# A change to a kernel

A Trainium2 kernel in raw Bass. Each change is traced through the code before it is run; then its result is given, and at the end why.

## The inputs

From the reference program:

~~~python
kernel_name = 'mk_vit_tower_cls_d1_tok_img1024_r4_3e3c8e'
~~~

The reference program's inputs, by name, type and shape:

~~~text
x: float32 [16, 3, 96, 96]
cls_tok: float32 [1, 1, 256]
L0_tok_W: float32 [768, 256]
L0_attn_slope_rate: float32 [8, 1, 1]
L0_attn_qkvu_w: float32 [1024, 256]
L0_attn_qkvu_b: float32 [1024]
L0_attn_out_w: float32 [256, 256]
L0_attn_out_b: float32 [256]
L0_attn_theta: float32 [8, 1, 32]
L0_ffn_w1: float32 [1024, 256]
L0_ffn_b1: float32 [1024]
L0_ffn_w2: float32 [256, 1024]
L0_ffn_b2: float32 [256]
~~~

## The kernel

This version passes the check below. Parts that the changes do not touch are left out, as marked.

~~~python
from contextlib import ExitStack
import concourse.bass as bass
from concourse import mybir
F32 = mybir.dt.float32
F32R = mybir.dt.float32r
BF16 = mybir.dt.bfloat16
ALU = mybir.AluOpType
ACT = mybir.ActivationFunctionType
AX_X = mybir.AxisListType.X
P = 128
B = 16
IMG, PATCH, CH = 96, 16, 3
GRID = IMG // PATCH
N = GRID * GRID + 1
T = B * N
TT = (T + P - 1) // P
TP = TT * P
TX = (B - 2) * N + P
D = 256
KD = D // P
KF = CH * PATCH * PATCH // P
H, DH = 8, 32
F = 1024
FT = F // P
HB = B // 2
HN = HB * N
PAIRS = HB // 2
QP = 2
QUARTERS = 2 * PAIRS // QP
QN = 2 * QP * N
TILE_QUARTER = [(min(P * (i + 1), T) - 1) // QN for i in range(TT)]
NA = H // 2
LN_EPS, RMS_EPS, Q_EPS = 1e-5, 1e-6, 1e-8
MAGIC = 1.5 * 2.0 ** 23
TWO_PI = (6.28125, 1.9350051879882812e-3, 3.0198e-07)
PI_SAFE = 3.1415925
C_QKVU, C_B1, C_B2, C_THETA = 0, 4 * KD, 4 * KD + FT, 5 * KD + FT
N_COLS = 6 * KD + FT
R_SLOPE, R_VB, R_OB, R_CLS = 0, H, H + D, H + 2 * D
N_ROW = H + 3 * D
S_ID, S_RAMP, S_TRIL, S_CLS = 0, P, P + N, P + 2 * N
N_CONST = P + 2 * N + TT
CONSTS = 12
W_CHUNKS = 3
ACC_BANKS, ACC_BANKS_LATE = (0, 1, 4, 5, 6, 7), (0, 1)
B_TR, B_OUT, B_SCORE = 2, 2, 4
FFN1_BANK = [4, 0, 6, 2]
def tok(i):
    return min(P, T - P * i)
def vit_block(nc, patches, w_tok, w_qkvu, w_out, w1, w2, cols, row, consts, out):
    ctx = ExitStack()
    with ctx:
        def sb(name, shape, dt=F32):
            return ctx.enter_context(nc.sbuf_tensor(name, shape, dt))
        def sem(name):
            return ctx.enter_context(nc.semaphore(name))
# ... lines 57 to 85 left out
        rotT = sb("rotT", [P, 2, NA, T])
# ... lines 87 to 92 left out
        wo = sb("wo", [P, KD, D])
        hb = sb("hb", [P, TT, D])
        rms = sb("rms", [P, TT])
        rrms = sb("rrms", [P, TT])
        w1s = sb("w1s", [P, FT, D])
        w1q = sb("w1q", [P, FT, D], BF16)
        w2s = sb("w2s", [P, KD, F])
        w2q = sb("w2q", [P, KD, F], BF16)
        wmax = sb("wmax", [P, FT + KD])
        wscale = sb("wscale", [P, FT + KD])
        winv = sb("winv", [P, FT + KD])
        mxh = sb("mxh", [P, TT])
        mx1 = sb("mx1", [P, TT])
        gm = sb("gm", [P, 2, 2])
        sc = sb("sc", [P, 2, 2])
        hmx = sb("hmx", [P, FT])
        deq = sb("deq", [P, 4, FT + KD])
        q1 = sb("q1", [P, KD, T], BF16)
        stats2 = sb("stats2", [P, TT, 6])
        mv2 = sb("mv2", [P, TT, 2])
        veps2 = sb("veps2", [P, TT])
        rstd2 = sb("rstd2", [P, TT])
        h2, xn2 = sb("h2", [P, TT, D]), xn
        wT = wq[:, :, :].rearrange("p k f -> p (k f)").bitcast(BF16)
        w1T = wT[:, 0:KD * F].rearrange("p (k f) -> p k f", k=KD)
        w2T = wT[:, KD * F:2 * KD * F].rearrange("p (t d) -> p t d", t=FT)
        xflat = xraw[:, :, :, :].rearrange("p a b c -> p (a b c)")
        xh = xflat[:, 0:2 * KD * T].rearrange("p (s t) -> p s t", t=T)
        hT = rotT[:, :, :, :].rearrange("p a b t -> p (a b) t")
        q2 = rot[:, :, :, :, :].rearrange("p a b c t -> p (a b c t)").bitcast(BF16).rearrange("p (f t) -> p f t", t=T)
        res = y
        ps = ctx.enter_context(nc.psum_tensor("ps", [P, 8, 512], F32))
# ... lines 125 to 137 left out
        acc_read_dve, acc_read_act = sem("acc_read_dve"), sem("acc_read_act")
# ... lines 139 to 141 left out
        v_odd_in = [sem(f"v_odd_in{hf}") for hf in range(2)]
        rot_done = sem("rot_done")
        rotT_in = [[sem(f"rotT_in{x}{hf}") for hf in range(2)] for x in range(2)]
        score_done, em_done, pv_done = sem("score_done"), sem("em_done"), sem("pv_done")
        y_done, sq_done = sem("y_done"), sem("sq_done")
        hb_done = sem("hb_done")
        rrms_done = sem("rrms_done")
        ln2_stat, ln2_mv, ln2_veps, ln2_rstd = sem("ln2_stat"), sem("ln2_mv"), sem("ln2_veps"), sem("ln2_rstd")
        mxh_done, mx1_step = sem("mxh_done"), sem("mx1_step")
        xn2_done = sem("xn2_done")
        ident_done, wmax_done, wscale_done = sem("ident_done"), sem("wmax_done"), sem("wscale_done")
        deq_step = sem("deq_step")
        winv_done, wround_done, wquant_done = sem("winv_done"), sem("wround_done"), sem("wquant_done")
        mx_done, gmax_done, scale_step = sem("mx_done"), sem("gmax_done"), sem("scale_step")
        q1_round, q1_done = sem("q1_round"), sem("q1_done")
        ffn1_done, hT_done, hmax_done = sem("ffn1_done"), sem("hT_done"), sem("hmax_done")
        inv_done = sem("inv_done")
        deq1_done, deq2_done = sem("deq1_done"), sem("deq2_done")
        q2_round_act, q2_round_dve, q2_round_pool = sem("q2_round_act"), sem("q2_round_dve"), sem("q2_round_pool")
        q2_done = sem("q2_done")
        resb_done = sem("resb_done")
        ffn2_done, res_done, stored = sem("ffn2_done"), sem("res_done"), sem("stored")
        block = ctx.enter_context(nc.Block())
        acc_order = [("tok", i) for i in range(TT)]
        acc_order += [(x, 0, m) for x in "qk" for m in range(KD)]
        acc_order += [("v", 0, p) for p in range(PAIRS)] + [("q", 1, m) for m in range(KD)] + [("u", 0, 0)]
        n_early = len(acc_order)
        acc_order += [("u", 0, 1), ("k", 1, 0), ("k", 1, 1)] + [("v", 1, p) for p in range(PAIRS)] + [("ssq", 0)]
        acc_order += [("u", 1, m) for m in range(KD)] + [("out", 0), ("wT", 0), ("ssq", 1), ("out", 1), ("wT", 1)]
        acc_order += [("ln2", 0), ("wT", 2), ("ln2", 1), ("ssq", 2), ("out", 2)]
        n_late = len(acc_order)
        last_bank = {("wT", 3): 4, ("ssq", 3): 6, ("out", 3): 5, ("out", 4): 7,
                     ("ln2", 2): 0, ("ln2", 3): 2, ("ln2", 4): 3}
        acc_order += list(last_bank)
        by_act = ("q", "k", "u", "wT", "ln2")
        banks = [ACC_BANKS[n % 6] if n < n_early else ACC_BANKS_LATE[n % 2] if n < n_late else last_bank[what]
                 for n, what in enumerate(acc_order)]
        def acc_bank(*what):
            return banks[acc_order.index(what)]
        def acc_ready(*what):
            return acc_order.index(what) + 1
        def acc_read(n):
            act = acc_order[n][0] in by_act
            return (acc_read_act if act else acc_read_dve,
                    sum((a[0] in by_act) == act for a in acc_order[:n + 1]))
        def read_value(*what):
            return acc_read(acc_order.index(what))[1]
        def last_in_bank(bank, before):
            return max(n for n in range(before) if banks[n] == bank)
        def ssq_tiles(g):
            return range(g, g + 1) if g < 3 else range(3, TT)
        def quarter_view(ap, qt):
            return ap[:, :, qt * QN:(qt + 1) * QN].rearrange("q k (p e n) -> q k p e n", e=2, n=N)
        def rounding_f(ft):
            return ft % 2 == 1
        def rounding_pool(ft):
            return ft in (4, 6)
        @block.sync
        def _(sp):
            kc = KF // W_CHUNKS
            for c in range(W_CHUNKS):
                cut = slice(c * kc, (c + 1) * kc)
                sp.dma_start(wtok[:, cut, :], w_tok[:, cut, :]).then_inc(wtok_in[c], 16)
                sp.dma_start(xraw[:, 0, cut, :], patches[0][:, cut, :]).then_inc(x0_in[c], 16)
            for i in range(1, TT):
                sp.dma_start(xraw[:, i, :, :], patches[i]).then_inc(x_in[i], 16)
                if 1 < i < 2 + KD:
                    sp.dma_start(wq[:, i - 2, :], w_qkvu[:, i - 2, :]).then_inc(wq_in[i - 2], 16)
            sp.dma_start(w1s[:, :, :], w1).then_inc(w1_in, 16)
            sp.dma_start(wo[:, :, :], w_out).then_inc(wo_in, 16)
            sp.dma_start(w2s[:, :, :], w2).then_inc(w2_in, 16)
            for hf in range(2):
                for x in range(2):
                    sp.wait_ge(rot_done, 4 * hf + 2 * x + 2)
                    for c in range(2):
                        sp.dma_start(rotT[:, x, c::2, hf * HN:(hf + 1) * HN],
                                     rot[64 * c:64 * c + 64, x, :, :, :]).then_inc(rotT_in[x][hf], 16)
                sp.wait_ge(acc_read_dve, read_value("v", hf, PAIRS - 1))
                cut = slice(hf * PAIRS, (hf + 1) * PAIRS)
                sp.dma_start(v_odd[64:P, cut, :], v[N:N + 64, cut, :]).then_inc(v_odd_in[hf], 16)
            for m in range(KD):
                for hf in range(2):
                    cut = slice(hf * HN, (hf + 1) * HN)
                    sp.wait_ge(res_done, 2 * m + hf + 1)
                    sp.dma_start(out[m][:, cut], res[:, m, cut]).then_inc(stored, 16)
            sp.wait_ge(stored, 16 * 2 * KD)
        @block.gpsimd
        def _(pool):
            nc.gpsimd.memset(filler[:, :], 1.0).then_inc(filler_set, 1)
            pool.dma_start(vec[:, :], cols).then_inc(small_in, 16)
            pool.dma_start(cst[:, :], consts).then_inc(small_in, 16)
            pool.dma_start(rowb[:, :], row.partition_broadcast(P)).then_inc(row_in, 16)
            nc.gpsimd.memset(ones[:, :], 1.0).then_inc(consts_set, 1)
            nc.gpsimd.memset(magic[:, :], MAGIC).then_inc(consts_set, 1)
            nc.gpsimd.memset(minus_magic[:, :], -MAGIC).then_inc(consts_set, 1)
            nc.gpsimd.memset(half_pi[:, :], PI_SAFE / 2).then_inc(consts_set, 1)
            nc.gpsimd.memset(minus_half[:, :], -0.5).then_inc(consts_set, 1)
            nc.gpsimd.memset(mxh[:, TT - 1:TT], -3e38).then_inc(consts_set, 1)
            nc.gpsimd.memset(mv2[:, TT - 1, :], 0.0).then_inc(consts_set, 1)
            nc.gpsimd.memset(veps2[:, TT - 1:TT], 1.0).then_inc(consts_set, 1)
            for k in range(KD):
                nc.gpsimd.memset(sq[:, k, T:TP], 0.0).then_inc(consts_set, 1)
            for xt in (xT_hi, xT_lo):
                nc.gpsimd.memset(xt[:, :, T:TX].bitcast(F32), 0.0).then_inc(consts_set, 1)
            pool.wait_ge(consts_set, CONSTS)
            pool.wait_ge(row_in, 16)
            def inv_sqrt(dst, src, n):
                return nc.gpsimd.tensor_tensor(dst, src, minus_half[0:n, 0:dst.shape[1]], ALU.pow)
            def wq_low(c):
                k, cut = c // 2, slice(c % 2 * 2 * D, (c % 2 + 1) * 2 * D)
                pool.wait_ge(wq_hi_done, k + 1)
                nc.gpsimd.tensor_tensor(wq_lo[:, k, cut], wq[:, k, cut], wq_hi[:, k, cut].bitcast(F32),
                                        ALU.subtract).then_inc(wq_lo_pool, 1)
            for i in range(TT):
                pool.wait_ge(ln1_veps, i + 1)
                inv_sqrt(rstd[0:tok(i), i:i + 1], veps[0:tok(i), i:i + 1], tok(i)).then_inc(ln1_rstd, 1)
                if 1 <= i < 3:
                    wq_low(i - 1)
            for i in range(TT):
                pool.wait_ge(h_ready, i + 1)
                nc.gpsimd.tensor_tensor(hb[0:tok(i), i, :], h[0:tok(i), i, :], rowb[0:tok(i), R_OB:R_OB + D],
                                        ALU.add).then_inc(hb_done, 1)
            def scale_weights(a):
                pool.wait_ge(winv_done, a + 1)
                for j in range((0, FT)[a], (FT, FT + KD)[a]):
                    src = w1s[:, j, :] if a == 0 else w2s[:, j - FT, :]
                    nc.gpsimd.tensor_scalar(src, src, winv[:, j:j + 1], MAGIC, ALU.mult, ALU.add).then_inc(wround_done, 1)
            def rms_scale(g):
                tiles = ssq_tiles(g)
                pool.wait_ge(acc_read_dve, read_value("ssq", g))
                inv_sqrt(rrms[:, tiles.start:tiles.stop], rms[:, tiles.start:tiles.stop], P).then_inc(rrms_done, 1)
            def ln2_scale(lo, hi):
                pool.wait_ge(ln2_veps, hi)
                inv_sqrt(rstd2[:, lo:hi], veps2[:, lo:hi], P).then_inc(ln2_rstd, 1)
            scale_weights(0)
            scale_weights(1)
# ... lines 278 to 285 left out
            def largest(a):
                pool.wait_ge(mx_done, a + 1)
                nc.gpsimd.partition_all_reduce(gm[:, a, 1:2], gm[:, a, 0:1], P,
                                               bass.bass_isa.ReduceOp.max).then_inc(gmax_done, 1)
            deq_n = [0]
            def dequant(a):
                cut, b = ((slice(0, FT), vec[:, C_B1:C_B1 + FT]), (slice(FT, FT + KD), vec[:, C_B2:C_B2 + KD]))[a]
                def then(ins):
                    deq_n[0] += 1
                    ins.then_inc(deq_step, 1)
                    pool.wait_ge(deq_step, deq_n[0])
                pool.wait_ge(inv_done, a + 1)
                then(nc.gpsimd.tensor_scalar(deq[:, 0, cut], wscale[:, cut], sc[:, a, 0:1], None, ALU.mult))
                then(nc.gpsimd.tensor_scalar(deq[:, 1, cut], winv[:, cut], sc[:, a, 1:2], None, ALU.mult))
                then(nc.gpsimd.tensor_tensor(deq[:, 2, cut], b, deq[:, 1, cut], ALU.mult))
                then(nc.gpsimd.tensor_scalar(deq[:, 2, cut], deq[:, 2, cut], MAGIC, MAGIC, ALU.add, ALU.subtract))
                nc.gpsimd.tensor_tensor(deq[:, 3, cut], deq[:, 2, cut], deq[:, 0, cut], ALU.mult)\
                    .then_inc((deq1_done, deq2_done)[a], 1)
            largest(0)
            dequant(0)
            largest(1)
            pool.wait_ge(inv_done, 2)
            for ft in range(FT):
                if rounding_pool(ft):
                    nc.gpsimd.tensor_scalar(hT[:, ft, :], hT[:, ft, :], sc[:, 1, 1:2], MAGIC, ALU.mult,
                                            ALU.add).then_inc(q2_round_pool, 1)
            dequant(1)
        @block.scalar
        def _(act):
            def high(dst, src):
                return nc.scalar.activation(dst, src, ACT.Copy)
            def xT_high(i):
                act.wait_ge(xnT_done, i + 1)
                act.wait_ge(consts_set, CONSTS)
                high(xT_hi[:, :, P * i:P * i + tok(i)],
                     ps[:, B_TR + i % 2, 0:2 * P].rearrange("p (k t) -> p k t", k=KD)[:, :, 0:tok(i)])\
                    .then_inc(xT_hi_done, 1)
            nc.scalar.preload_act_table(ACT.Exp)
            act.wait_ge(consts_set, CONSTS)
            act.wait_ge(small_in, 32)
            act.wait_ge(row_in, 16)
            for hd in range(H):
                nc.scalar.activation(mask[:, hd % 2, hd // 2, :], cst[:, S_TRIL:S_TRIL + N], ACT.Exp,
                                     scale=rowb[:, R_SLOPE + hd:R_SLOPE + hd + 1]).then_inc(mask_done, 1)
            act.wait_ge(ang_ready, 1)
            nc.scalar.activation(trig[:, 0, :, :], ang[:, 2, :, :], ACT.Sin, bias=half_pi[:, :],
                                 scale=-1.0).then_inc(trig_done, 1)
            nc.scalar.activation(trig[:, 1, :, :], ang[:, 1, :, :], ACT.Sin).then_inc(trig_done, 1)
            def wq_high(k):
                act.wait_ge(wq_in[k], 16)
                high(wq_hi[:, k, :], wq[:, k, :]).then_inc(wq_hi_done, 1)
            wq_high(0)
# ... lines 338 to 341 left out
            def silu(x, hf, m):
                act.wait_ge(acc_filled, acc_ready("qk"[x], hf, m))
                if hf:
                    act.wait_ge(rot_done, 2 * (x + 1))
                col = C_QKVU + 2 * x + m
                nc.scalar.activation(act_qk[:, x, m, :], ps[:, acc_bank("qk"[x], hf, m), 0:HN], ACT.Silu,
                                     bias=vec[:, col:col + 1]).then_inc(acc_read_act, 1)
            def gate(hf):
                for m in range(KD):
                    act.wait_ge(acc_filled, acc_ready("u", hf, m))
                    col = C_QKVU + 3 * KD + m
                    nc.scalar.activation(u[:, m, hf * HN:(hf + 1) * HN], ps[:, acc_bank("u", hf, m), 0:HN], ACT.Identity,
                                         bias=vec[:, col:col + 1]).then_inc(acc_read_act, 1)
            def squares(qt):
                for e in range(2):
                    act.wait_ge(y_done, 2 * qt + e + 1)
                    nc.scalar.activation(quarter_view(sq, qt)[:, :, :, e, :],
                                         ps[:, B_OUT + e, 0:KD * QP * N].rearrange("q (k p n) -> q k p n", k=KD, n=N),
                                         ACT.Square).then_inc(sq_done, 1)
            def weights_round(a):
                src, dst = ((w1s, w1q), (w2s, w2q))[a]
                rows = (FT // 2, KD // 2)[a]
                for c in range(2):
                    act.wait_ge(wround_done, a * FT + (c + 1) * rows)
                    cut = slice(c * rows, (c + 1) * rows)
                    nc.scalar.activation(dst[:, cut, :], src[:, cut, :], ACT.Identity,
                                         bias=minus_magic[:, :]).then_inc(wquant_done, 1)
            def weights_T(j):
                act.wait_ge(acc_filled, acc_ready("wT", j))
                src = ps_bf[:, acc_bank("wT", j), :]
                if j < KD:
                    nc.scalar.activation(w1T[:, j, :], src, ACT.Copy).then_inc(acc_read_act, 1)
                else:
                    c = j - KD
                    nc.scalar.activation(w2T[:, 4 * c:4 * c + 4, :], src.rearrange("p (t d) -> p t d", d=D),
                                         ACT.Copy).then_inc(acc_read_act, 1)
            def xh_out(i):
                act.wait_ge(acc_filled, acc_ready("ln2", i))
                nc.scalar.activation(xh[:, :, P * i:P * i + tok(i)],
                                     ps[:, acc_bank("ln2", i), :].rearrange("p (s t) -> p s t", t=P)[:, :, 0:tok(i)],
                                     ACT.Copy).then_inc(acc_read_act, 1)
            silu(0, 0, 0)
            xT_high(3)
# ... lines 385 to 396 left out
            squares(1)
            gate(1)
            weights_T(0)
            weights_T(1)
            xh_out(0)
            squares(2)
            weights_T(2)
            xh_out(1)
            squares(3)
            weights_T(3)
            xh_out(2)
            xh_out(3)
            xh_out(4)
            act.wait_ge(deq1_done, 1)
            for ft in range(FT):
                act.wait_ge(ffn1_done, ft + 1)
                b0 = FFN1_BANK[ft % 4]
                nc.scalar.activation(hT[:, ft, :].rearrange("p (a t) -> p a t", a=2), ps[:, b0:b0 + 2, 0:HN], ACT.Relu,
                                     bias=deq[:, 3, ft:ft + 1], scale=deq[:, 0, ft:ft + 1]).then_inc(hT_done, 1)
            act.wait_ge(inv_done, 2)
            act.wait_ge(hmax_done, FT)
            for ft in range(FT):
                if rounding_f(ft):
                    nc.scalar.activation(hT[:, ft, :], hT[:, ft, :], ACT.Identity, bias=magic[:, :],
                                         scale=sc[:, 1, 1:2]).then_inc(q2_round_act, 1)
            act.wait_ge(deq2_done, 1)
            for m in range(KD):
                nc.scalar.activation(xh[:, KD + m, :], xh[:, KD + m, :], ACT.Identity,
                                     bias=deq[:, 3, FT + m:FT + m + 1]).then_inc(resb_done, 1)
        @block.vector
        def _(dve):
            V = nc.vector
            def low(dst, src, hi):
                return V.tensor_tensor(dst, src, hi.bitcast(F32), ALU.subtract)
            def ln1_stats(i):
                n = tok(i)
                dve.wait_ge(acc_filled, acc_ready("tok", i))
                V.scalar_tensor_tensor(out=h[0:n, i, :], in0=rowb[0:n, R_CLS:R_CLS + D],
                                       scalar=cst[0:n, S_CLS + i:S_CLS + i + 1], in1=ps[0:n, acc_bank("tok", i), 0:D],
                                       op0=ALU.mult, op1=ALU.add).then_inc(acc_read_dve, 1)
                dve.wait_ge(h_ready, i + 1)
                V.bn_stats(stats[0:n, i, :], h[0:n, i, :]).then_inc(ln1_stat, 1)
                dve.wait_ge(ln1_stat, i + 1)
                V.bn_aggr(mv[0:n, i, :], stats[0:n, i, :]).then_inc(ln1_mv, 1)
                dve.wait_ge(ln1_mv, i + 1)
                V.tensor_scalar_add(veps[0:n, i:i + 1], mv[0:n, i, 1:2], LN_EPS).then_inc(ln1_veps, 1)
            def ln1_apply(i):
                n = tok(i)
                dve.wait_ge(ln1_rstd, i + 1)
                V.tensor_scalar(xn[0:n, i, :], h[0:n, i, :], mv[0:n, i, 0:1], rstd[0:n, i:i + 1],
                                ALU.subtract, ALU.mult).then_inc(xn_done, 1)
            def xT_low(i):
                dve.wait_ge(xT_hi_done, i + 1)
                low(xT_lo[:, :, P * i:P * i + tok(i)],
                    ps[:, B_TR + i % 2, 0:2 * P].rearrange("p (k t) -> p k t", k=KD)[:, :, 0:tok(i)],
                    xT_hi[:, :, P * i:P * i + tok(i)]).then_inc(xT_lo_done, 1)
            ang_n = [0]
            def ang_then(ins):
                ang_n[0] += 1
                ins.then_inc(ang_step, 1)
                dve.wait_ge(ang_step, ang_n[0])
            a, r, k = ang[:, 0, :, :], ang[:, 1, :, :], ang[:, 3, :, :]
            def angles_turns():
                dve.wait_ge(small_in, 32)
                for t in range(KD):
                    ang_then(V.tensor_scalar(ang[:, 0, t, :], cst[:, S_RAMP:S_RAMP + N],
                                             vec[:, C_THETA + t:C_THETA + t + 1], None, ALU.mult))
                ang_then(V.tensor_scalar(k, a, 1.0 / 6.283185307179586, MAGIC, ALU.mult, ALU.add))
                ang_then(V.tensor_scalar_sub(k, k, MAGIC))
            def angles_reduce():
                src = a
                for part in TWO_PI:
                    ang_then(V.scalar_tensor_tensor(out=r, in0=k, scalar=-part, in1=src, op0=ALU.mult, op1=ALU.add))
                    src = r
            def angles_end():
                ang_then(V.tensor_scalar(r, r, -PI_SAFE, PI_SAFE, ALU.max, ALU.min))
                V.scalar_tensor_tensor(out=ang[:, 2, :, :], in0=r, scalar=-1.0, in1=r, op0=ALU.mult,
                                       op1=ALU.max).then_inc(ang_ready, 1)
            def wq_low(c):
                k, cut = c // 2, slice(c % 2 * 2 * D, (c % 2 + 1) * 2 * D)
                dve.wait_ge(wq_hi_done, k + 1)
                low(wq_lo[:, k, cut], wq[:, k, cut], wq_hi[:, k, cut]).then_inc(wq_lo_dve, 1)
            def weight_max(a, lo, hi):
                src, first = ((w1s, 0), (w2s, FT))[a]
                dve.wait_ge((w1_in, w2_in)[a], 16)
                V.tensor_reduce(wmax[:, first + lo:first + hi], src[:, lo:hi, :], AX_X, ALU.max,
                                apply_absolute_value=True).then_inc(wmax_done, 1)
            def weight_scales(a):
                cut = (slice(0, FT), slice(FT, FT + KD))[a]
                dve.wait_ge(wmax_done, (2, 3)[a])
                V.tensor_scalar(wscale[:, cut], wmax[:, cut], Q_EPS, 1.0 / 127.0, ALU.max, ALU.mult)\
                    .then_inc(wscale_done, 1)
                dve.wait_ge(wscale_done, a + 1)
                V.reciprocal(winv[:, cut], wscale[:, cut]).then_inc(winv_done, 1)
            angles_turns()
            dve.wait_ge(row_in, 16)
# ... lines 493 to 517 left out
            def values(hf, p):
                dve.wait_ge(acc_filled, acc_ready("v", hf, p))
                V.tensor_tensor(v[:, hf * PAIRS + p, :], ps[:, acc_bank("v", hf, p), 0:D], rowb[:, R_VB:R_VB + D],
                                ALU.add).then_inc(acc_read_dve, 1)
# ... lines 522 to 531 left out
            def gated(qt):
                dve.wait_ge(pv_done, (qt + 1) * QP)
                dve.wait_ge(acc_read_act, read_value("u", qt * QN // HN, 1))
                for e in range(2):
                    V.tensor_tensor(quarter_view(y, qt)[:, :, :, e, :],
                                    ps[:, B_OUT + e, 0:KD * QP * N].rearrange("q (k p n) -> q k p n", k=KD, n=N),
                                    quarter_view(u, qt)[:, :, :, e, :], ALU.mult).then_inc(y_done, 1)
            def rms_stat(g):
                tiles = ssq_tiles(g)
                dve.wait_ge(acc_filled, acc_ready("ssq", g))
                V.tensor_scalar(rms[:, tiles.start:tiles.stop], ps[:, acc_bank("ssq", g), 0:len(tiles)], 1.0 / D,
                                RMS_EPS, ALU.mult, ALU.add).then_inc(acc_read_dve, 1)
            def residual(i):
                n = tok(i)
                dve.wait_ge(acc_filled, acc_ready("out", i))
                dve.wait_ge(rrms_done, min(i, 3) + 1)
                dve.wait_ge(hb_done, i + 1)
                V.scalar_tensor_tensor(out=h2[0:n, i, :], in0=ps[0:n, acc_bank("out", i), 0:D],
                                       scalar=rrms[0:n, i:i + 1], in1=hb[0:n, i, :],
                                       op0=ALU.mult, op1=ALU.add).then_inc(acc_read_dve, 1)
            def ln2_stats(*tiles):
                dve.wait_ge(consts_set, CONSTS)
                for i in tiles:
                    dve.wait_ge(acc_read_dve, read_value("out", i))
                    V.bn_stats(stats2[0:tok(i), i, :], h2[0:tok(i), i, :]).then_inc(ln2_stat, 1)
                for i in tiles:
                    dve.wait_ge(ln2_stat, i + 1)
                    V.bn_aggr(mv2[0:tok(i), i, :], stats2[0:tok(i), i, :]).then_inc(ln2_mv, 1)
                for i in tiles:
                    dve.wait_ge(ln2_mv, i + 1)
                    V.tensor_scalar_add(veps2[0:tok(i), i:i + 1], mv2[0:tok(i), i, 1:2], LN_EPS).then_inc(ln2_veps, 1)
            def ln2_max(*tiles):
                for i in tiles:
                    V.reduce_max(mxh[0:tok(i), i:i + 1], h2[0:tok(i), i, :], AX_X).then_inc(mxh_done, 1)
            def ln2_apply(i):
                n = tok(i)
                dve.wait_ge(ln2_rstd, min(i, 3) + 1)
                V.tensor_scalar(xn2[0:n, i, :], h2[0:n, i, :], mv2[0:n, i, 0:1], rstd2[0:n, i:i + 1],
                                ALU.subtract, ALU.mult).then_inc(xn2_done, 1)
            rotate(0, 0)
            xT_low(3)
# ... lines 573 to 602 left out
            mask_scores(6)
            ln2_apply(1)
            gated(2)
            mask_scores(7)
            rms_stat(2)
            residual(2)
            ln2_stats(2)
            gated(3)
            ln2_max(2)
            ln2_apply(2)
            rms_stat(3)
            residual(3)
            residual(4)
            ln2_stats(3, 4)
            ln2_max(3, 4)
            ln2_apply(3)
            ln2_apply(4)
            steps = [0]
            def then(ins):
                steps[0] += 1
                ins.then_inc(scale_step, 1)
                dve.wait_ge(scale_step, steps[0])
            def act_scale(a):
                dve.wait_ge(gmax_done, a + 1)
                then(V.tensor_scalar(sc[:, a, 0:1], gm[:, a, 1:2], Q_EPS, 1.0 / 255.0, ALU.max, ALU.mult))
                V.reciprocal(sc[:, a, 1:2], sc[:, a, 0:1]).then_inc(inv_done, 1)
                dve.wait_ge(inv_done, a + 1)
            dve.wait_ge(mxh_done, TT)
            V.tensor_tensor(mx1[:, :], mxh[:, :], mv2[:, :, 0], ALU.subtract).then_inc(mx1_step, 1)
            dve.wait_ge(mx1_step, 1)
            V.tensor_tensor(mx1[:, :], mx1[:, :], rstd2[:, :], ALU.mult).then_inc(mx1_step, 1)
            dve.wait_ge(mx1_step, 2)
            V.reduce_max(gm[:, 0, 0:1], mx1[:, :], AX_X).then_inc(mx_done, 1)
            act_scale(0)
            dve.wait_ge(acc_read_act, read_value("ln2", TT - 1))
            for hf in range(2):
                cut = slice(hf * HN, (hf + 1) * HN)
                V.tensor_scalar(xh[:, 0:KD, cut], xh[:, 0:KD, cut], sc[:, 0, 1:2], MAGIC, ALU.mult,
                                ALU.add).then_inc(q1_round, 1)
                dve.wait_ge(q1_round, hf + 1)
                V.tensor_scalar(q1[:, :, cut], xh[:, 0:KD, cut], MAGIC, 0.0, ALU.subtract,
                                ALU.max).then_inc(q1_done, 1)
            for ft in range(FT):
                dve.wait_ge(hT_done, ft + 1)
                V.reduce_max(hmx[:, ft:ft + 1], hT[:, ft, :], AX_X).then_inc(hmax_done, 1)
            dve.wait_ge(hmax_done, FT)
            V.reduce_max(gm[:, 1, 0:1], hmx[:, :], AX_X).then_inc(mx_done, 1)
            act_scale(1)
            def round_own(ft):
                V.tensor_scalar(hT[:, ft, :], hT[:, ft, :], sc[:, 1, 1:2], MAGIC, ALU.mult,
                                ALU.add).then_inc(q2_round_dve, 1)
            def by_vector(ft):
                return not rounding_f(ft) and not rounding_pool(ft)
            round_own(0)
            for ft in range(FT):
                nxt = ft + 1
                if by_vector(nxt) and nxt < FT:
                    round_own(nxt)
                engine = rounding_f if rounding_f(ft) else rounding_pool if rounding_pool(ft) else by_vector
                seen = {rounding_f: q2_round_act, rounding_pool: q2_round_pool, by_vector: q2_round_dve}[engine]
                dve.wait_ge(seen, sum(map(engine, range(ft + 1))))
                V.tensor_scalar_sub(q2[:, ft, :], hT[:, ft, :], MAGIC).then_inc(q2_done, 1)
            for m in range(KD):
                dve.wait_ge(ffn2_done, m + 1)
                dve.wait_ge(deq2_done, 1)
                dve.wait_ge(resb_done, m + 1)
                for hf in range(2):
                    cut = slice(hf * HN, (hf + 1) * HN)
                    V.scalar_tensor_tensor(out=res[:, m, cut], in0=ps[:, 2 * m + hf, 0:HN],
                                           scalar=deq[:, 0, FT + m:FT + m + 1], in1=xh[:, KD + m, cut],
                                           op0=ALU.mult, op1=ALU.add).then_inc(res_done, 1)
        @block.tensor
        def _(pe):
            def acc_slot_free(*what):
                n = acc_order.index(what)
                if banks[n] in banks[:n]:
                    pe.wait_ge(*acc_read(last_in_bank(banks[n], n)))
                if n >= n_late and banks[n] >= B_SCORE:
                    pe.wait_ge(em_done, 2 * PAIRS)
                elif n >= n_late and banks[n] >= B_OUT:
                    pe.wait_ge(sq_done, 2 * QUARTERS)
            def keep_warm(bank, n):
                for _ in range(n):
                    nc.tensor.matmul(ps[:, bank, :], filler[:, 0:P], filler[:, :], start=True, stop=True)
            def split_product(out_, pairs):
                terms = [(l[a], r[b]) for l, r in pairs for a, b in ((0, 0), (0, 1), (1, 0))]
                for n, (l, r) in enumerate(terms):
                    last = nc.tensor.matmul(out_, l, r, start=n == 0, stop=n == len(terms) - 1)
                return last
            def embed(i):
# ... lines 693 to 696 left out
                for k in range(KF):
# ... lines 698 to 701 left out
                    last = nc.tensor.matmul(ps[0:n, acc_bank("tok", i), 0:D], xraw[:, i, k, 0:n], wtok[:, k, :],
                                            start=k == 0, stop=k == KF - 1)
                last.then_inc(acc_filled, 1)
            def transpose_ln1(i):
                pe.wait_ge(xn_done, i + 1)
                if i >= 2:
                    pe.wait_ge(xT_lo_done, i - 1)
                for k in range(KD):
                    last = nc.tensor.transpose(ps[:, B_TR + i % 2, k * P:k * P + tok(i)],
                                               xn[0:tok(i), i, k * P:(k + 1) * P], ident[0:tok(i), 0:tok(i)])
                last.then_inc(xnT_done, 1)
            def channel_proj(name, hf, m):
                acc_slot_free(name, hf, m)
                col = "qkvu".index(name) * D + m * P
                split_product(ps[:, acc_bank(name, hf, m), 0:HN],
                              [((wq_hi[:, k, col:col + P], wq_lo[:, k, col:col + P]),
                                (xT_hi[:, k, hf * HN:(hf + 1) * HN], xT_lo[:, k, hf * HN:(hf + 1) * HN]))
                               for k in range(KD)]).then_inc(acc_filled, 1)
            def value_proj(hf, p):
                acc_slot_free("v", hf, p)
                first = (hf * HB + 2 * p) * N
                split_product(ps[:, acc_bank("v", hf, p), 0:D],
                              [((xT_hi[:, k, first:first + P], xT_lo[:, k, first:first + P]),
                                (wq_hi[:, k, 2 * D:3 * D], wq_lo[:, k, 2 * D:3 * D]))
                               for k in range(KD)]).then_inc(acc_filled, 1)
            def scores(p):
# ... lines 728 to 736 left out
                for a in range(NA):
                    for e in range(2):
                        b = 2 * p + e
                        for c in range(2):
                            rows = slice(64 * c, 64 * c + 64)
                            last = nc.tensor.matmul(ps[64 * e:64 * e + N, B_SCORE + 2 * (p % 2) + c, a * N:(a + 1) * N],
                                                    rotT[rows, 1, a, b * N:(b + 1) * N],
                                                    rotT[rows, 0, a, b * N:(b + 1) * N], start=True, stop=True)
                last.then_inc(score_done, 1)
            def mix(p):
                hf, qt, q = p // PAIRS, p // QP, p % QP
                if p == 0:
                    pe.wait_ge(xT_lo_done, TT)
                elif q == 0:
                    pe.wait_ge(y_done, 2 * qt)
                    pe.wait_ge(sq_done, 2 * qt)
                pe.wait_ge(em_done, p + 1)
                if p % PAIRS == 0:
                    pe.wait_ge(v_odd_in[hf], 16)
                for hd in range(H):
                    for e in range(2):
                        col = (hd // 4) * QP * N + q * N
                        last = nc.tensor.matmul(ps[32 * (hd % 4):32 * (hd % 4) + 32, B_OUT + e, col:col + N],
                                                (v, v_odd)[e][64 * e:64 * e + N, p, DH * hd:DH * (hd + 1)],
                                                em[64 * e:64 * e + N, p % 2, hd % 2, hd // 2, :],
                                                start=True, stop=True)
                last.then_inc(pv_done, 1)
            def sum_squares(g):
                acc_slot_free("ssq", g)
                tiles = ssq_tiles(g)
                pe.wait_ge(sq_done, 2 * (TILE_QUARTER[tiles[-1]] + 1))
                for i in tiles:
                    for k in range(KD):
                        last = nc.tensor.matmul(ps[:, acc_bank("ssq", g), i - g:i - g + 1],
                                                sq[:, k, P * i:P * (i + 1)], ones[:, :],
                                                start=k == 0, stop=k == KD - 1)
                last.then_inc(acc_filled, 1)
            def out_proj(i):
                acc_slot_free("out", i)
                pe.wait_ge(y_done, 2 * (TILE_QUARTER[i] + 1))
                pe.wait_ge(wo_in, 16)
                for k in range(KD):
                    last = nc.tensor.matmul(ps[0:tok(i), acc_bank("out", i), 0:D], y[:, k, P * i:P * i + tok(i)],
                                            wo[:, k, :], start=k == 0, stop=k == KD - 1)
                last.then_inc(acc_filled, 1)
            def transpose_weights(j):
                acc_slot_free("wT", j)
                pe.wait_ge(wquant_done, 2 * (1 + j // KD))
                pe.wait_ge(ident_done, 1)
                for n in range(8):
                    if j < KD:
                        src = w1q[:, n, j * P:(j + 1) * P]
                    else:
                        ft = 4 * (j - KD) + n // 2
                        src = w2q[:, n % 2, ft * P:(ft + 1) * P]
                    last = nc.tensor.transpose(ps_bf[:, acc_bank("wT", j), n * P:(n + 1) * P], src, ident_bf[:, :])
                last.then_inc(acc_filled, 1)
            def transpose_ln2(i):
                acc_slot_free("ln2", i)
                pe.wait_ge(xn2_done, i + 1)
                for s in range(2 * KD):
                    src = (xn2, h2)[s // KD]
                    last = nc.tensor.transpose(ps[:, acc_bank("ln2", i), s * P:s * P + tok(i)],
                                               src[0:tok(i), i, (s % KD) * P:(s % KD + 1) * P],
                                               ident[0:tok(i), 0:tok(i)])
                last.then_inc(acc_filled, 1)
            pe.wait_ge(filler_set, 1)
            keep_warm(B_TR, 5)
# ... lines 805 to 852 left out
            scores(5)
            out_proj(1)
            transpose_weights(1)
            mix(4)
            scores(6)
            transpose_ln2(0)
            mix(5)
            transpose_weights(2)
            scores(7)
            transpose_ln2(1)
            sum_squares(2)
            out_proj(2)
            mix(6)
            mix(7)
            transpose_weights(3)
            sum_squares(3)
            out_proj(3)
            out_proj(4)
            transpose_ln2(2)
            pe.wait_ge(acc_read_dve, read_value("out", 2))
            keep_warm(1, 9)
            transpose_ln2(3)
            transpose_ln2(4)
            keep_warm(1, 6)
            for ft in range(FT):
                if ft < 4:
                    for bank in (FFN1_BANK[ft], FFN1_BANK[ft] + 1):
                        pe.wait_ge(*acc_read(last_in_bank(bank, len(acc_order))))
                else:
                    pe.wait_ge(hT_done, ft - 3)
                for hf in range(2):
                    if ft == 0:
                        pe.wait_ge(q1_done, hf + 1)
                    for k in range(KD):
                        last = nc.tensor.matmul(ps[:, FFN1_BANK[ft % 4] + hf, 0:HN], w1T[:, k, ft * P:(ft + 1) * P],
                                                q1[:, k, hf * HN:(hf + 1) * HN], start=k == 0, stop=k == KD - 1)
                last.then_inc(ffn1_done, 1)
            pe.wait_ge(hT_done, 5)
            keep_warm(4, 14)
            pe.wait_ge(hT_done, FT)
            pe.wait_ge(acc_read_act, read_value("wT", 2 * KD - 1))
            for ft in range(FT):
                pe.wait_ge(q2_done, ft + 1)
                for m in range(KD):
                    for hf in range(2):
                        last = nc.tensor.matmul(ps[:, 2 * m + hf, 0:HN], w2T[:, ft, m * P:(m + 1) * P],
                                                q2[:, ft, hf * HN:(hf + 1) * HN], start=ft == 0, stop=ft == FT - 1)
                    if ft == FT - 1:
                        last.then_inc(ffn2_done, 1)
_ARGS = ["patches", "w_tok", "w_qkvu", "w_out", "w1", "w2", "cols", "row", "consts"]
def kernel(x, cls_tok, L0_tok_W, L0_attn_slope_rate, L0_attn_qkvu_w, L0_attn_qkvu_b, L0_attn_out_w, L0_attn_out_b,
           L0_attn_theta, L0_ffn_w1, L0_ffn_b1, L0_ffn_w2, L0_ffn_b2):
    import numpy as np
    import concourse.bacc as bacc
    from concourse.bass_utils import run_bass_kernel_spmd
    def tiles(a, n):
        return np.ascontiguousarray(np.asarray(a).reshape(n, P, -1).transpose(1, 0, 2))
    x = np.asarray(x)
    pt = x.reshape(B, CH, GRID, PATCH, GRID, PATCH).transpose(0, 1, 3, 5, 2, 4).reshape(B, N - 1, KF * P)
    full = np.zeros((TP, KF * P), x.dtype)
    full[:T].reshape(B, N, KF * P)[:, 1:] = pt
    patches = np.ascontiguousarray(full.reshape(TT, P, KF, P).transpose(0, 3, 2, 1))
    def col(a):
        return np.asarray(a).reshape(-1, P).T
    consts = np.zeros((P, N_CONST), np.float32)
    consts[:, S_ID:S_ID + P] = np.eye(P)
    consts[:, S_RAMP:S_RAMP + N] = np.arange(N)
    for e in range(2):
        consts[64 * e:64 * e + N, S_TRIL:S_TRIL + N] = np.triu(np.ones((N, N)))
    token = np.arange(TP).reshape(TT, P).T
    consts[:, S_CLS:S_CLS + TT] = (token % N == 0) & (token < T)
    arrays = {
        "patches": patches,
        "w_tok": tiles(L0_tok_W, KF),
        "w_qkvu": tiles(np.asarray(L0_attn_qkvu_w).T, KD),
        "w_out": tiles(np.asarray(L0_attn_out_w).T, KD),
        "w1": tiles(L0_ffn_w1, FT),
        "w2": tiles(L0_ffn_w2, KD),
        "cols": np.ascontiguousarray(np.concatenate([col(L0_attn_qkvu_b), col(L0_ffn_b1), col(L0_ffn_b2),
                                                     col(L0_attn_theta)], axis=1)),
        "row": np.concatenate([np.asarray(L0_attn_slope_rate).reshape(H), np.asarray(L0_attn_qkvu_b)[2 * D:3 * D],
                               np.asarray(L0_attn_out_b), np.asarray(cls_tok).reshape(D)]),
        "consts": consts,
    }
    nc = bacc.Bacc("TRN2", target_bir_lowering=False, num_devices=1)
    aps = {n: nc.dram_tensor(n, arrays[n].shape, mybir.dt.from_np(arrays[n].dtype), kind="ExternalInput").ap()
           for n in _ARGS}
    out = nc.dram_tensor("out", (KD, P, T), F32, kind="ExternalOutput").ap()
    vit_block(nc, **aps, out=out)
    r = run_bass_kernel_spmd(nc, [arrays], core_ids=[0])
    got = r.results[0]["out"]
    return np.ascontiguousarray(got.reshape(D, B, N).transpose(1, 2, 0))
~~~

## The check

Each version is built for the chip and then run in the instruction-level simulator with its race detector on. The run must end, and the outputs must be finite and agree with the reference within bounds. A version can fail by a data race, a semaphore race, a deadlock, NaN or inf, wrong values, a read of memory that it has not written, or a refusal by the build. The simulator fills memory that was never written with NaN and refuses most reads of bytes that still belong to an earlier tile. The race detector takes semaphore waits and drains, with what follows from them, as order. Queue order serves between TensorE's matmuls and transposes, except in the row-tile case below; on another engine it does not order a compute instruction's write after an earlier compute instruction's read, whatever the distance. It also counts as data races, when nothing orders them, two engines on one PSUM bank and 32-partition quadrant, reads included; two matmuls from different row tiles of one tiling mode into one bank and quadrant; and two Pool instructions in which different Q7 cores both read or both write the same 16 partitions, the cores being counted from each operand's start partition. A wait on an engine's compute instruction covers its earlier compute instructions. Most reads of SBUF or PSUM bytes last written under another tensor's name are refused, padding included.

## Change 1, to the kernel above

~~~diff
--- before.py
+++ after.py
@@ -6,7 +6,7 @@
 BF16 = mybir.dt.bfloat16
 ALU = mybir.AluOpType
 ACT = mybir.ActivationFunctionType
-AX_X = mybir.AxisListType.X
+AX_X, AX_XY = mybir.AxisListType.X, mybir.AxisListType.XY
 P = 128
 B = 16
 IMG, PATCH, CH = 96, 16, 3
@@ -105,7 +105,7 @@
         mx1 = sb("mx1", [P, TT])
         gm = sb("gm", [P, 2, 2])
         sc = sb("sc", [P, 2, 2])
-        hmx = sb("hmx", [P, FT])
+        hmx = sb("hmx", [P, 2, FT])
         deq = sb("deq", [P, 4, FT + KD])
         q1 = sb("q1", [P, KD, T], BF16)
         stats2 = sb("stats2", [P, TT, 6])
@@ -154,12 +154,12 @@
         winv_done, wround_done, wquant_done = sem("winv_done"), sem("wround_done"), sem("wquant_done")
         mx_done, gmax_done, scale_step = sem("mx_done"), sem("gmax_done"), sem("scale_step")
         q1_round, q1_done = sem("q1_round"), sem("q1_done")
-        ffn1_done, hT_done, hmax_done = sem("ffn1_done"), sem("hT_done"), sem("hmax_done")
+        ffn1_done, hT_done, hmax_done, hmx_done = sem("ffn1_done"), sem("hT_done"), sem("hmax_done"), sem("hmx_done")
         inv_done = sem("inv_done")
         deq1_done, deq2_done = sem("deq1_done"), sem("deq2_done")
         q2_round_act, q2_round_dve, q2_round_pool = sem("q2_round_act"), sem("q2_round_dve"), sem("q2_round_pool")
         q2_done = sem("q2_done")
-        resb_done = sem("resb_done")
+        resb_act, resb_pool = sem("resb_act"), sem("resb_pool")
         ffn2_done, res_done, stored = sem("ffn2_done"), sem("res_done"), sem("stored")
         block = ctx.enter_context(nc.Block())
         acc_order = [("tok", i) for i in range(TT)]
@@ -305,11 +305,15 @@
             dequant(0)
             largest(1)
             pool.wait_ge(inv_done, 2)
+            dequant(1)
             for ft in range(FT):
                 if rounding_pool(ft):
+                    pool.wait_ge(hT_done, ft + 1)
                     nc.gpsimd.tensor_scalar(hT[:, ft, :], hT[:, ft, :], sc[:, 1, 1:2], MAGIC, ALU.mult,
                                             ALU.add).then_inc(q2_round_pool, 1)
-            dequant(1)
+            pool.wait_ge(acc_read_act, read_value("ln2", TT - 1))
+            nc.gpsimd.tensor_scalar(xh[:, KD + 1, :], xh[:, KD + 1, :], deq[:, 3, FT + 1:FT + 2], 1.0, ALU.add,
+                                    ALU.mult).then_inc(resb_pool, 1)
         @block.scalar
         def _(act):
             def high(dst, src):
@@ -409,20 +413,18 @@
             xh_out(4)
             act.wait_ge(deq1_done, 1)
             for ft in range(FT):
-                act.wait_ge(ffn1_done, ft + 1)
+                act.wait_ge(hmax_done, ft + 1)
                 b0 = FFN1_BANK[ft % 4]
                 nc.scalar.activation(hT[:, ft, :].rearrange("p (a t) -> p a t", a=2), ps[:, b0:b0 + 2, 0:HN], ACT.Relu,
                                      bias=deq[:, 3, ft:ft + 1], scale=deq[:, 0, ft:ft + 1]).then_inc(hT_done, 1)
             act.wait_ge(inv_done, 2)
-            act.wait_ge(hmax_done, FT)
             for ft in range(FT):
                 if rounding_f(ft):
                     nc.scalar.activation(hT[:, ft, :], hT[:, ft, :], ACT.Identity, bias=magic[:, :],
                                          scale=sc[:, 1, 1:2]).then_inc(q2_round_act, 1)
             act.wait_ge(deq2_done, 1)
-            for m in range(KD):
-                nc.scalar.activation(xh[:, KD + m, :], xh[:, KD + m, :], ACT.Identity,
-                                     bias=deq[:, 3, FT + m:FT + m + 1]).then_inc(resb_done, 1)
+            nc.scalar.activation(xh[:, KD, :], xh[:, KD, :], ACT.Identity,
+                                 bias=deq[:, 3, FT:FT + 1]).then_inc(resb_act, 1)
         @block.vector
         def _(dve):
             V = nc.vector
@@ -615,8 +617,15 @@
             residual(4)
             ln2_stats(3, 4)
             ln2_max(3, 4)
+            dve.wait_ge(ln2_rstd, 4)
+            dve.wait_ge(mxh_done, TT)
+            V.tensor_tensor(mx1[:, :], mxh[:, :], mv2[:, :, 0], ALU.subtract).then_inc(mx1_step, 1)
             ln2_apply(3)
+            dve.wait_ge(mx1_step, 1)
+            V.tensor_tensor(mx1[:, :], mx1[:, :], rstd2[:, :], ALU.mult).then_inc(mx1_step, 1)
             ln2_apply(4)
+            dve.wait_ge(mx1_step, 2)
+            V.reduce_max(gm[:, 0, 0:1], mx1[:, :], AX_X).then_inc(mx_done, 1)
             steps = [0]
             def then(ins):
                 steps[0] += 1
@@ -627,47 +636,55 @@
                 then(V.tensor_scalar(sc[:, a, 0:1], gm[:, a, 1:2], Q_EPS, 1.0 / 255.0, ALU.max, ALU.mult))
                 V.reciprocal(sc[:, a, 1:2], sc[:, a, 0:1]).then_inc(inv_done, 1)
                 dve.wait_ge(inv_done, a + 1)
-            dve.wait_ge(mxh_done, TT)
-            V.tensor_tensor(mx1[:, :], mxh[:, :], mv2[:, :, 0], ALU.subtract).then_inc(mx1_step, 1)
-            dve.wait_ge(mx1_step, 1)
-            V.tensor_tensor(mx1[:, :], mx1[:, :], rstd2[:, :], ALU.mult).then_inc(mx1_step, 1)
-            dve.wait_ge(mx1_step, 2)
-            V.reduce_max(gm[:, 0, 0:1], mx1[:, :], AX_X).then_inc(mx_done, 1)
             act_scale(0)
-            dve.wait_ge(acc_read_act, read_value("ln2", TT - 1))
             for hf in range(2):
+                dve.wait_ge(acc_read_act, read_value("ln2", (2, TT - 1)[hf]))
                 cut = slice(hf * HN, (hf + 1) * HN)
                 V.tensor_scalar(xh[:, 0:KD, cut], xh[:, 0:KD, cut], sc[:, 0, 1:2], MAGIC, ALU.mult,
                                 ALU.add).then_inc(q1_round, 1)
                 dve.wait_ge(q1_round, hf + 1)
                 V.tensor_scalar(q1[:, :, cut], xh[:, 0:KD, cut], MAGIC, 0.0, ALU.subtract,
                                 ALU.max).then_inc(q1_done, 1)
+            def hidden_max(ft):
+                dve.wait_ge(hmax_done, ft + 1)
+                V.tensor_scalar(hmx[:, 1, ft:ft + 1], hmx[:, 0, ft:ft + 1], deq[:, 0, ft:ft + 1],
+                                deq[:, 3, ft:ft + 1], ALU.mult, ALU.add).then_inc(hmx_done, 1)
             for ft in range(FT):
+                dve.wait_ge(ffn1_done, ft + 1)
+                b0 = FFN1_BANK[ft % 4]
+                V.tensor_reduce(hmx[:, 0, ft:ft + 1], ps[:, b0:b0 + 2, 0:HN], AX_XY, ALU.max).then_inc(hmax_done, 1)
+                if ft == 0:
+                    dve.wait_ge(deq1_done, 1)
+                else:
+                    hidden_max(ft - 1)
+            hidden_max(FT - 1)
+            dve.wait_ge(hmx_done, FT)
+            V.reduce_max(gm[:, 1, 0:1], hmx[:, 1, :], AX_X).then_inc(mx_done, 1)
+            act_scale(1)
+            def round_own(ft, cut=slice(0, T)):
                 dve.wait_ge(hT_done, ft + 1)
-                V.reduce_max(hmx[:, ft:ft + 1], hT[:, ft, :], AX_X).then_inc(hmax_done, 1)
-            dve.wait_ge(hmax_done, FT)
-            V.reduce_max(gm[:, 1, 0:1], hmx[:, :], AX_X).then_inc(mx_done, 1)
-            act_scale(1)
-            def round_own(ft):
-                V.tensor_scalar(hT[:, ft, :], hT[:, ft, :], sc[:, 1, 1:2], MAGIC, ALU.mult,
+                V.tensor_scalar(hT[:, ft, cut], hT[:, ft, cut], sc[:, 1, 1:2], MAGIC, ALU.mult,
                                 ALU.add).then_inc(q2_round_dve, 1)
-            def by_vector(ft):
-                return not rounding_f(ft) and not rounding_pool(ft)
-            round_own(0)
-            for ft in range(FT):
-                nxt = ft + 1
-                if by_vector(nxt) and nxt < FT:
-                    round_own(nxt)
-                engine = rounding_f if rounding_f(ft) else rounding_pool if rounding_pool(ft) else by_vector
-                seen = {rounding_f: q2_round_act, rounding_pool: q2_round_pool, by_vector: q2_round_dve}[engine]
-                dve.wait_ge(seen, sum(map(engine, range(ft + 1))))
+            halves = [slice(0, HN), slice(HN, T)]
+            for cut in halves:
+                round_own(0, cut)
+            for hf, cut in enumerate(halves):
+                dve.wait_ge(q2_round_dve, hf + 1)
+                V.tensor_scalar_sub(q2[:, 0, cut], hT[:, 0, cut], MAGIC).then_inc(q2_done, 1)
+            round_own(2)
+            for ft in range(1, FT):
+                if rounding_f(ft):
+                    dve.wait_ge(q2_round_act, (ft + 1) // 2)
+                elif rounding_pool(ft):
+                    dve.wait_ge(q2_round_pool, ft // 2 - 1)
+                else:
+                    dve.wait_ge(q2_round_dve, 3)
                 V.tensor_scalar_sub(q2[:, ft, :], hT[:, ft, :], MAGIC).then_inc(q2_done, 1)
+            dve.wait_ge(deq2_done, 1)
             for m in range(KD):
-                dve.wait_ge(ffn2_done, m + 1)
-                dve.wait_ge(deq2_done, 1)
-                dve.wait_ge(resb_done, m + 1)
-                for hf in range(2):
-                    cut = slice(hf * HN, (hf + 1) * HN)
+                dve.wait_ge((resb_act, resb_pool)[m], 1)
+                for hf, cut in enumerate(halves):
+                    dve.wait_ge(ffn2_done, 2 * m + hf + 1)
                     V.scalar_tensor_tensor(out=res[:, m, cut], in0=ps[:, 2 * m + hf, 0:HN],
                                            scalar=deq[:, 0, FT + m:FT + m + 1], in1=xh[:, KD + m, cut],
                                            op0=ALU.mult, op1=ALU.add).then_inc(res_done, 1)
@@ -865,11 +882,12 @@
             mix(6)
             mix(7)
             transpose_weights(3)
+            pe.wait_ge(acc_read_dve, read_value("out", 2))
+            keep_warm(1, 5)
             sum_squares(3)
             out_proj(3)
             out_proj(4)
             transpose_ln2(2)
-            pe.wait_ge(acc_read_dve, read_value("out", 2))
             keep_warm(1, 9)
             transpose_ln2(3)
             transpose_ln2(4)
@@ -891,14 +909,22 @@
             keep_warm(4, 14)
             pe.wait_ge(hT_done, FT)
             pe.wait_ge(acc_read_act, read_value("wT", 2 * KD - 1))
-            for ft in range(FT):
-                pe.wait_ge(q2_done, ft + 1)
+            def add_hidden(ft, m, hf):
+                pe.wait_ge(q2_done, hf + 1 if ft == 0 else ft + 2)
+                return nc.tensor.matmul(ps[:, 2 * m + hf, 0:HN], w2T[:, ft, m * P:(m + 1) * P],
+                                        q2[:, ft, hf * HN:(hf + 1) * HN], start=ft == 0, stop=ft == FT - 1)
+            for hf in range(2):
+                for m in range(KD):
+                    add_hidden(0, m, hf)
+            for ft in range(1, FT - 3):
                 for m in range(KD):
                     for hf in range(2):
-                        last = nc.tensor.matmul(ps[:, 2 * m + hf, 0:HN], w2T[:, ft, m * P:(m + 1) * P],
-                                                q2[:, ft, hf * HN:(hf + 1) * HN], start=ft == 0, stop=ft == FT - 1)
-                    if ft == FT - 1:
-                        last.then_inc(ffn2_done, 1)
+                        add_hidden(ft, m, hf)
+            for m in range(KD):
+                for hf in range(2):
+                    for ft in range(FT - 3, FT):
+                        last = add_hidden(ft, m, hf)
+                    last.then_inc(ffn2_done, 1)
 _ARGS = ["patches", "w_tok", "w_qkvu", "w_out", "w1", "w2", "cols", "row", "consts"]
 def kernel(x, cls_tok, L0_tok_W, L0_attn_slope_rate, L0_attn_qkvu_w, L0_attn_qkvu_b, L0_attn_out_w, L0_attn_out_b,
            L0_attn_theta, L0_ffn_w1, L0_ffn_b1, L0_ffn_w2, L0_ffn_b2):
~~~

### Trace

1. The hunks, in order.
- `AX_XY` is added. `hmx` grows to `[P, 2, FT]`, 32 more bytes per partition.
- Semaphores: `hmx_done` is new, and `resb_done` splits into `resb_act` and `resb_pool`.
- Pool: `dequant(1)` moves ahead of the rounding of `hT[4]` and `hT[6]`, which gain `hT_done` waits. A residual-bias `tensor_scalar` on `xh[:, KD + 1, :]` is added.
- ACT: Relu now waits `hmax_done` instead of `ffn1_done`. `act.wait_ge(hmax_done, FT)` is removed. One residual add remains.
- DVE: the `mx1` chain is interleaved with `ln2_apply`, and the q1 wait is split per half. The hidden maximum is taken from PSUM. `hT[0]` is rounded in halves, and `ffn2_done` is counted per bank.
- PE: the `out 2` wait moves earlier with `keep_warm(1, 5)`. FFN2 is reordered.

2. `mx1` chain. Could it read an unfinished `mv2` or `rstd2`? `dve.wait_ge(ln2_rstd, 4)` comes first; `ln2_apply` uses 4 as its largest count too. `ln2_rstd` follows `ln2_veps`, which follows `ln2_mv`. `mxh` is covered by `mxh_done` at 5. Rows 80 to 127 of tile 4 come from the Pool memsets, waited through `consts_set`. The second and third steps wait `mx1_step` 1 and 2. Ordered.

3. q1 halves. HN = 296, so half 0 reads columns 0..295, from tiles 0, 1 and 2 (0..383). The wait is `read_value("ln2", 2)`, and ACT runs `weights_T(3)`, `xh_out(2)`, `xh_out(3)`, `xh_out(4)` in the same order as `acc_order`. Tiles 3 and 4 start at column 384, so a concurrent `xh_out(3)` is disjoint from half 0. Half 1 waits for tile 4.

4. Moved `pe.wait_ge(acc_read_dve, read_value("out", 2))`. Can it deadlock? DVE's `residual(2)` precedes `gated(3)` and needs `ssq 2`, `out 2` and `rrms_done` 3. PE has issued `sum_squares(2)` and `out_proj(2)`, and scores and mixes up to 7, before the wait. The exact place of `rms_scale(2)` on Pool is left out. Bank: entry 35 is `("out", 2)` at `ACC_BANKS_LATE[35 % 2]`, bank 1, and it is that bank's last user before FFN1. No conflict in the printed lines.

5. Hidden maximum against PSUM banks. At ft = 0 DVE waits `ffn1_done` 1, reduces banks 4 and 5 over XY (2 by 296) and increments `hmax_done`. ACT then waits 1 and reads the same banks, so the two readers are serial. At ft = 4 PE waits `hT_done` 1 before rewriting banks 4 and 5. That Relu followed the DVE read, so both readers are done. At ft = 7 PE waits `hT_done` 4. `keep_warm(4, 14)` waits `hT_done` 5, covering the second use of bank 4. FFN2 on banks 0..3 waits `hT_done` 8. The banks are safe.

6. Does the maximum stay right? `deq[:, 0]` is positive, so `max(ps) * scale + bias` equals the maximum before Relu. A negative result is covered by `Q_EPS, ..., ALU.max`. Each `hidden_max(ft)` waits `hmax_done` at ft + 1, and the final reduce waits `hmx_done` at 8. Values hold. No cycle either: PE at ft = 4 needs ACT's Relu 0, which needs only `hmax_done` 1 and `deq1_done`.

7. Removed `act.wait_ge(hmax_done, FT)`. Formerly DVE increments of `hmax_done` followed `dve.wait_ge(hT_done, ft + 1)`, so that wait also told ACT that its own Relu writes were complete. What now orders Relu of `hT[5]` and `hT[7]` before the ACT rounding, which reads and rewrites `hT[:, ft, :]`? The remaining wait is `act.wait_ge(inv_done, 2)`. Its chain runs through `act_scale(1)`, `gmax_done` 2, `mx_done` 2, `hmx_done` 8, `hmax_done` 8 and `ffn1_done` 8. The last FFN1 matmuls waited `hT_done` 4. So the chain proves Relu 0..3 complete, covering `hT[1]` and `hT[3]`, and nothing about Relu 5 or 7. DVE's first `hT_done` wait is in `round_own(0, cut)`, after `inv_done` 2 was incremented.

8. Does ACT queue order close it? Between Relu 7 and rounding 7 stand the roundings of 1, 3 and 5. The check takes waits and drains as order and lends queue order to TensorE alone. The Trainium skill, VectorE page, reports a stale same-engine read for consecutive operations, a ScalarE accumulator used as a scale included, and says the compiler needs a semaphore there. It also says one intervening DVE operation removed the stale result, so on the chip this distance may hide it. That is not a wait, so the pair remains unordered.

9. Pool's moved `dequant(1)`. Its last instruction writes `deq[:, 3, 8:10]` and increments `deq2_done`. The added `tensor_scalar` on `xh[:, KD + 1, :]` reads `deq[:, 3, FT + 1:FT + 2]`. Pool waits in between are `hT_done` 5, `hT_done` 7 and `acc_read_act`, all from ACT work that does not follow `deq2_done`. Pool itself never waits `deq2_done`, whereas every earlier step of `dequant` waits `deq_step`. Both instructions start at partition 0, so each core reads its own partitions, and the different-core clause does not apply. Still, no semaphore orders write and read: a second pair of the same kind.

10. The new Pool operands themselves: all SBUF, with a [P, 1] pointer and an immediate, and ALU operations used elsewhere on Pool. `xh` row KD + 1 is complete by the `ln2` wait. ACT's row KD is covered through DVE's `ln2` wait before `inv_done`.

11. Rounding counts. `q2_round_dve` reaches 1 and 2 for the halves and 3 for ft = 2. Odd ft waits ACT 1, 2, 3, 4; ft = 4 and 6 wait Pool 1 and 2. `q2_done` totals 9; ft = 0 uses hf + 1, ft = 1 uses 3, ft = 7 uses 9. FFN2 covers ft 0, 1..4 and 5..7 in each of banks 0..3, with start at 0 and stop at 7. `ffn2_done` reaches 4 in the m, hf order that DVE awaits. These agree.

12. Weighing. Banks, counts and values stand. Two same-engine read-after-write pairs lost or lack a wait: ACT on `hT[5]` and `hT[7]`, met first, and Pool on `deq[:, 3, 9]`. The missing order is a matter of the code on any schedule; the remaining doubt is whether the detector accepts several intervening instructions as separation. The forecast is a data race on the ACT rounding of `hT`.

Verdict before the run: it fails with a data race (chance of passing: 30 in 100).

### Result

The version failed with a data race.

~~~text
RaceCondition: Single-core race (core 0)
READ(rotT) without proper synchronization with prior op WRITE(rotT) which is Activation instruction #56, but this READ is only synchronized with Activation instructions through #54.
Prior Instruction I-313 : ACT Activation wait:S[hmax_done]>=6 out=[dt.float32@rotT_set+2960:[[4736, 128], [1, 592]]] in=[dt.float32@ps_set:[[4096, 128], [512, 2], [1, 296]], dt.float32@deq_set+35:[[40, 128], [1, 1]], dt.float32@deq_set+5:[[40, 128], [1, 1]], 0] func=ActivationFunctionType.Relu  update:S[hT_done]++1
Current Instruction I-321 : ACT Activation out=[dt.float32@rotT_set+2960:[[4736, 128], [1, 592]]] in=[dt.float32@rotT_set+2960:[[4736, 128], [1, 592]], dt.float32@magic_set:[[1, 128], [1, 1]], dt.float32@sc_set+3:[[4, 128], [1, 1]], 0] func=ActivationFunctionType.Identity  update:S[q2_round_act]++1
~~~

## Trying a fix

Step 7 found it: I-313 is the Relu of hT[5] (offset 2960 = 5 * 592, ACT #56), I-321 its rounding, and #54 is Relu 3. Rounding needs an hT_done wait. Step 9 names the same slip on Pool, where deq[:, 3, 9] needs deq2_done.

~~~diff
--- before.py
+++ after.py
@@ -313,4 +313,5 @@
                                             ALU.add).then_inc(q2_round_pool, 1)
             pool.wait_ge(acc_read_act, read_value("ln2", TT - 1))
+            pool.wait_ge(deq2_done, 1)
             nc.gpsimd.tensor_scalar(xh[:, KD + 1, :], xh[:, KD + 1, :], deq[:, 3, FT + 1:FT + 2], 1.0, ALU.add,
                                     ALU.mult).then_inc(resb_pool, 1)
@@ -421,4 +422,5 @@
             for ft in range(FT):
                 if rounding_f(ft):
+                    act.wait_ge(hT_done, ft + 1)
                     nc.scalar.activation(hT[:, ft, :], hT[:, ft, :], ACT.Identity, bias=magic[:, :],
                                          scale=sc[:, 1, 1:2]).then_inc(q2_round_act, 1)
~~~

The ACT wait at ft + 1 covers the Relu of that very tile, and all eight Relus are issued before it, so it cannot deadlock. Pool's wait follows its own increment of deq2_done, so it ends too. No count or buffer changes. The later FFN2 order, the bank reads and the residual adds recount well. The remaining doubt is a fault the stopped run had not reached. Chance of passing: 90 in 100.

The patched version passed the check.

The run confirms that both waits together pass the check; the patched version was not run on a chip. The patch cures the fault: each odd rounding now follows its own Relu, and the new count order stays. The waits for ft = 1 and 3 add nothing, since the chain already covered Relu 1 and 3. Rounding 5 can no longer overlap the end of Relu 5. No run tested the Pool wait alone, so its need is unproven by the check.

## Why change 1 failed

The deciding rule is the check's: outside TensorE, queue order is no order, so an in-place rounding needs a wait that reaches its own Relu. Before the change DVE ran `dve.wait_ge(hT_done, ft + 1)` before each `reduce_max` that incremented `hmax_done`, so `act.wait_ge(hmax_done, FT)` covered all eight Relus.

The chip is unclear: four activations separate the pair. The Trainium skill's VectorE page finds one intervening DVE operation enough there.

The trace in hindsight. Step 7 decided the case and holds. Step 4 calls `("out", 2)` the last user of bank 1 before FFN1; that is true only among the entries of `acc_order`, because `keep_warm(1, 5)`, `keep_warm(1, 9)` and `keep_warm(1, 6)` write the bank after it. They are TensorE writes behind the moved wait, so no conflict follows.

The doubt in steps 8 and 12, whether several intervening instructions satisfy the detector, is settled: Relu 6, Relu 7 and the roundings of 1 and 3 lay between and did not.

Step 9's pair stood in the code by the check's rule, but the message names only the ACT pair and no run tested the Pool pair alone; the patched version orders it with `pool.wait_ge(deq2_done, 1)`. Step 4 left the place of `rms_scale(2)` to omitted lines; the passing run shows no deadlock there.

To carry over. When a change moves a semaphore's increment ahead of the work it used to follow, or deletes a wait on it, list every pair of accesses that the wait was ordering, pairs on one engine included, and count how far the remaining chain reaches.
